# A change to a kernel

A Trainium2 kernel in raw Bass. Each change is traced through the code before it is run; then its result is given, and at the end why.

## The inputs

From the reference program:

~~~python
kernel_name = 'mk_gnn_preln_d1_gnn_r8_7d2c9c'
~~~

The reference program's inputs, by name, type and shape:

~~~text
x: float32 [6250, 128]
src: int32 [100000]
dst: int32 [100000]
edge_type_8: int32 [100000]
node_type_8: int32 [6250]
L0_gnn_Wk: float32 [2, 8, 128, 128]
L0_gnn_Wq: float32 [2, 8, 128, 128]
L0_gnn_Wv: float32 [2, 8, 128, 128]
L0_gnn_Wa: float32 [2, 8, 128, 128]
L0_gnn_pri: float32 [2, 8, 8]
L0_gnn_Watt: float32 [2, 8, 8, 16, 16]
L0_gnn_Wmsg: float32 [2, 8, 8, 16, 16]
L0_gnn_skip: float32 [2, 8]
L0_gnn_ln_g: float32 [2, 128]
L0_gnn_ln_b: float32 [2, 128]
L0_gnn_Wff: float32 [128, 128]
L0_gnn_bff: float32 [128]
~~~

## The kernel

This version passes the check below. Parts that the changes do not touch are left out, as marked.

~~~python
import concourse.bass as bass
from concourse import mybir
from contextlib import ExitStack
F32 = mybir.dt.float32
BF16 = mybir.dt.bfloat16
I32 = mybir.dt.int32
ALU = mybir.AluOpType
ACT = mybir.ActivationFunctionType
AX = mybir.AxisListType
P = 128
N = 6250
E = 100000
D = 128
H = 8
HS = D // H
TN = 8
R = 8
L = 2
NT = 50
NP = NT * P
G = 14
GH = G * H
B = 56
U = 4
T = B * G
EP = T * P
Q = 112
K7 = T // Q
W = K7 * P
NB = 16
BIG = 1e30
# ... lines 32 to 42 left out
def constants(nc, sb, sem):
    c = {}
    c["ident"] = sb("ident", [P, P])
    c["row"] = sb("row_iota", [P, P])
    c["before"] = sb("before", [P, P])
    c["ones"] = sb("ones", [P, P])
    c["tile_mask"] = sb("tile_mask", [GH, G])
    c["head_of_row"] = sb("head_of_row", [GH, H])
# ... lines 51 to 56 stand in the diff
        def _(pool):
# ... lines 58 to 64 stand in the diff
            g.affine_select(out=c["before"][:, :], in_=one[:, :], compare_op=ALU.is_ge, fill=0.0, base=-1,
                            pattern=[[1, P]], channel_multiplier=-1).then_inc(made, 1)
            g.affine_select(out=c["head_of_feature"][:, :], in_=one[0:H, :], compare_op=ALU.is_ge, fill=0.0,
# ... lines 68 to 81 stand in the diff
                                    c["ident"][0:GH, 0:GH].rearrange("p (g h) -> p h g", h=H),
                                    axis=AX.X, op=ALU.add).then_inc(copied, 1)
    return c
def edge_lists(nc, sem, dst, src, etype, edge_dst, edge_key, unsorted):
    full = E // W
    rest = E - full * W
    loaded, filled, keyed, stored, counted, summed = (sem(f"lists_{x}") for x in (
        "loaded", "filled", "keyed", "stored", "counted", "summed"))
    with ExitStack() as st:
        sb = lambda n, s, d=F32: st.enter_context(nc.sbuf_tensor(n, s, d))
        dsts, srcs, rels, prev = (sb(f"l_{x}", [Q, W], I32) for x in ("dst", "src", "rel", "prev"))
        lead = sb("l_lead", [1, 1], I32)
        falls, count, one = sb("l_falls", [Q, W]), sb("l_count", [Q, 1]), sb("l_one", [Q, 1])
        ps = st.enter_context(nc.psum_tensor("l_ps", [1, 1], F32))
# ... lines 96 to 131 left out
def edge_sort(nc, c, sem, edge_dst, edge_key, unsorted, slots):
    s = Signals(sem, "sort")
    C1, C2 = 10, 6
    with ExitStack() as st:
        sb = lambda n, sh, d=F32: st.enter_context(nc.sbuf_tensor(f"s_{n}", sh, d))
        dst, key = sb("dst", [P, T], I32), sb("key", [P, T], I32)
        dstf, number = sb("dstf", [P, T]), sb("number", [P, T])
        after, diag, same = sb("after", [P, P]), sb("diag", [P, P]), sb("same", [P, P])
        zero, count, run = sb("zero", [P, NT]), sb("count", [P, NT]), sb("run", [P, NT])
        col, rank, total, held, place = (sb(n, [P, 1]) for n in ("col", "rank", "total", "held", "place"))
        idx, key_c, to, to1 = (sb(n, [P, 1], I32) for n in ("idx", "key_c", "to", "to1"))
        ps = st.enter_context(nc.psum_tensor("s_ps", [P, P], F32))
# ... lines 144 to 150 left out
        with nc.Block() as block:
# ... lines 152 to 168 left out
                    def then(ins, wait=True):
                        k[0] += 1
                        ins.then_inc(s["dv"], 1)
                        if wait:
                            dve.wait_ge(s["dv"], at + k[0])
# ... lines 174 to 178 left out
                    then(v.tensor_tensor(after[:, :], after[:, :], c["ident"][:, :], ALU.subtract))
# ... lines 180 to 186 left out
                        then(v.tensor_scalar(diag[:, :], c["ident"][:, :], col[:, 0:1], None, ALU.mult))
# ... lines 188 to 220 left out
                    nc.tensor.matmul(ps1[:, :], c["before"][:, :], run[:, NT - 1:NT], start=True, stop=True).then_inc(s["pe"], 1)
            @block.gpsimd
            def _(pool):
                g = nc.gpsimd
                at = lambda ap: bass.IndirectOffsetOnAxis(ap=ap[:, 0:1], axis=0)
                def ready():
                    pool.sem_inc(s["go"], 1)
                with where_unsorted(pool):
# ... lines 229 to 241 left out
                    with pool.Fori(0, T) as t:
# ... lines 243 to 247 left out
                        g.indirect_dma_start(out=edge_dst.rearrange("(e o) -> e o", o=1), out_offset=at(to1), in_=idx[:, :],
                                             in_offset=None).then_inc(s["put"], 16)
                        g.indirect_dma_start(out=edge_key.rearrange("(e o) -> e o", o=1), out_offset=at(to), in_=key_c[:, :],
                                             in_offset=None).then_inc(s["put"], 16)
                        pool.wait_ge(s["put"], (t * 2 + T + 2) * 16)
                        ready()
                    pool.wait_ge(s["put"], 16 * 3 * T)
                    ready()
def edge_tables(nc, c, sem, x, ntype, edge_dst, edge_key, tab, scratch):
    s = Signals(sem, "tables")
    with ExitStack() as st:
        sb = lambda n, sh, d=F32: st.enter_context(nc.sbuf_tensor(n, sh, d))
        cur, prev, key, lo_i, hi_i = (sb(f"e_{n}", [Q, W], I32) for n in ("cur", "prev", "key", "lo_i", "hi_i"))
        start, cid, rank, keyf, lo, hi = (sb(f"e_{n}", [Q, W]) for n in ("start", "cid", "rank", "keyf", "lo", "hi"))
        base, w0 = sb("e_base", [Q, 1]), sb("e_w0", [Q, K7])
        w0_i = sb("e_w0_i", [Q, K7], I32)
# ... lines 264 to 273 stand in the diff
        xr = sb("e_xr", [P, NT, XW])
        ps_t = [st.enter_context(nc.psum_tensor(f"e_ps_t{u}", [P, K7 + 1, P], F32)) for u in range(2)]
        ps_h = st.enter_context(nc.psum_tensor("e_ps_h", [P, NT], F32))
        ps_s = st.enter_context(nc.psum_tensor("e_ps_s", [P, 256], F32))
# ... lines 278 to 284 stand in the diff
                sp.dma_start(cur[:, :], edge_dst[1:EP + 1].rearrange("(p w) -> p w", w=W)).then_inc(s["loaded"], 16)
                sp.dma_start(prev[:, :], edge_dst[0:EP].rearrange("(p w) -> p w", w=W)).then_inc(s["loaded"], 16)
                sp.dma_start(key[:, :], edge_key.rearrange("(p w) -> p w", w=W)).then_inc(s["loaded"], 16)
# ... lines 288 to 294 left out
                w0_d = scratch["w0"].rearrange("(b s) -> b s", s=NB)
                with nc.allow_non_contiguous_dma(reason="a few words, once"):
                    sp.dma_start(w0_d[:, 0:K7], w0_i[0:Q:2, :]).then_inc(s["stored"], 16)
                    sp.dma_start(w0_d[:, K7:G], w0_i[1:Q:2, :]).then_inc(s["stored"], 16)
                    sp.dma_start(w0_d[:, G:NB], w0_i[0:Q:2, 0:NB - G]).then_inc(s["stored"], 16)
# ... lines 300 to 306 stand in the diff
                rank_d = scratch["rank"].rearrange("(b g o e) -> g o b e", g=G, e=P, o=1)
                for g in range(G):
                    sp.dma_start(lrb[g * H:(g + 1) * H, :, :], rank_d[g].to_broadcast([H, B, P])).then_inc(s["lrb_in"], 16)
                sp.wait_ge(s["rows_in"], 48)
            @block.vector
            def _(dve):
                v = nc.vector
                n = [0]
                def did(ins):
                    ins.then_inc(s["dv"], 1)
                    n[0] += 1
                def then(ins):
                    did(ins)
                    dve.wait_ge(s["dv"], n[0])
# ... lines 321 to 329 left out
                then(v.tensor_scalar(cid[:, :], cid[:, :], ps_s[0:Q, 0:1], -1.0, ALU.add, ALU.add))
                c3 = cid[:, :].rearrange("p (k e) -> p k e", e=P)
                r3 = rank[:, :].rearrange("p (k e) -> p k e", e=P)
                s3 = start[:, :].rearrange("p (k e) -> p k e", e=P)
# ... lines 334 to 350 stand in the diff
                    v.tensor_tensor(hot_lo[u][:, :, :], row_b[:, :].rearrange("p (o e) -> p o e", o=1).to_broadcast([P, G, P]),
                                    lo_t[:, bass.ds(b * G, G)].rearrange("p (g o) -> p g o", o=1).to_broadcast([P, G, P]),
                                    ALU.is_equal).then_inc(s["hot"], 1)
# ... lines 354 to 358 left out
                dve.wait_ge(s["counted"], B + 1)
# ... lines 360 to 406 left out
            def _(act):
                def hots(b, u, i):
# ... lines 409 to 414 left out
                    nc.scalar.activation(hot_hi[u][:, :, :], off, ACT.Relu, bias=c["ones"][:, 0:1], scale=-1.0).then_inc(s["hot_hi"], 1)
# ... lines 416 to 421 left out
            def _(pool):
                g = nc.gpsimd
                g.memset(xr[:, :, :], 0.0).then_inc(s["filled"], 1)
# ... lines 425 to 430 stand in the diff
                        pool.wait_ge(s["hot_hi"], b - 1)
                    g.tensor_tensor(off_hi[u][:, :, :], row_b[:, 0:NT].rearrange("p (o e) -> p o e", o=1).to_broadcast([P, G, NT]),
                                    hi_t[:, bass.ds(b * G, G)].rearrange("p (g o) -> p g o", o=1).to_broadcast([P, G, NT]),
# ... lines 434 to 440 left out
                for i in range(NT):
                    g.indirect_dma_start(out=scratch["rows"][:, :], out_offset=bass.IndirectOffsetOnAxis(ap=compact[:, i:i + 1], axis=0),
                                         in_=xr[:, i, :], in_offset=None).then_inc(s["scattered"], 16)
                pool.wait_ge(s["scattered"], 16 * NT)
def node_stage(nc, c, s, put_out, spent, l, tab, scratch, acc, weights, out):
    q_out, h_out = ([s[f"{x}_out{u}"] for u in range(2)] if l < L else None for x in "qh")
    first, last = l == 0, l == L
    PAIRS = NT // 2
    P2 = 2 * P
    HALF_R = R * 2 * HS
# ... lines 451 to 454 left out
    with ExitStack() as st:
        sb = lambda n, sh, d=F32: st.enter_context(nc.sbuf_tensor(f"n{l}_{n}", sh, d))
        pb = lambda n, sh: st.enter_context(nc.psum_tensor(f"n{l}_{n}", sh, F32))
# ... lines 458 to 474 left out
        ids = [sb(f"ids{u}", [P, 1], I32) for u in range(2)]
        ps_turn = pb("ps_turn", [P, 2, 256])
        if not last:
# ... lines 478 to 484 left out
            ps_kv, ps_q, ps_rel = pb("ps_kv", [P, 2, P2]), pb("ps_q", [P, 2, 256]), pb("ps_rel", [P, 4, 2, HALF_R])
# ... lines 486 to 490 left out
        def over(engine, step):
            start, stop = 1, PAIRS - 4
            for p in range(-LIN, start):
                step(p, p % 2, p // 2)
            with engine.Fori(0, (stop - start) // 2) as i:
                for n in range(2):
                    step(i * 2 + (start + n), (start + n) % 2, i + (start + n) // 2)
            for p in range(stop, PAIRS):
                step(p, p % 2, p // 2)
        def real(p):
            return not isinstance(p, int) or 0 <= p < PAIRS
        def early(p, n):
            return isinstance(p, int) and p < n
        def pair(a, p):
            return a[:, bass.ds(p * 2, 2), :]
# ... lines 506 to 514 left out
        with nc.Block() as block:
# ... lines 516 to 519 left out
                def did(ins):
                    ins.then_inc(s["dv"], 1)
                    n[0] += 1
                def then(ins):
                    did(ins)
                    dve.wait_ge(s["dv"], n[0])
# ... lines 526 to 572 left out
                    def then(ins, wait=True):
                        k[0] += 1
                        ins.then_inc(s["norm"], 1)
                        if wait:
                            dve.wait_ge(s["norm"], p * NORM + k[0])
# ... lines 578 to 660 left out
                    load(xr[:, :, :], tiles(scratch["rows"]), s["rows"])
# ... lines 662 to 728 left out
                def turned(p, u):
                    act.wait_ge(s["turn"], p + 1)
                    if not early(p, 2):
                        act.wait_ge(s["y_ps"], p * 2 - 2)
                    a.activation(ht[u][:, :, :], ps_turn[:, 0, :].rearrange("p (t n) -> p t n", t=2), ACT.Copy).then_inc(s["ht"], 1)
# ... lines 734 to 771 left out
                def turn(p, u):
                    pe.wait_ge(s["norm"], (p + 1) * NORM)
                    if not early(p, 1):
                        pe.wait_ge(s["ht"], p)
                    for j in range(2):
                        ins = t_.transpose(ps_turn[:, 0, j * P:(j + 1) * P], final[u][:, j, :],
                                           c["ident"][:, :])
                    ins.then_inc(s["turn"], 1)
# ... lines 780 to 839 left out
            def _(pool):
# ... lines 841 to 843 left out
                def put(i, u, peeled=False):
# ... lines 845 to 852 left out
                    pool.sem_inc(s["go"], 1)
                    if last:
                        g.indirect_dma_start(out=out[:, :], out_offset=bass.IndirectOffsetOnAxis(ap=ids[u][:, :], axis=0),
                                             in_=y[u][:, :], in_offset=None, bounds_check=N - 1, oob_is_err=False).then_inc(put_out[u], 16)
                    else:
                        g.indirect_dma_start(out=scratch["kv"].rearrange("(n r) d -> n (r d)", r=R),
                                             out_offset=bass.IndirectOffsetOnAxis(ap=ids[u][:, :], axis=0),
                                             in_=kv[u][:, :, :, :].rearrange("p r a d -> p (r a d)"), in_offset=None).then_inc(put_out[u], 16)
                put(0, 0, True)
                put(0, 1, True)
                with pool.Fori(1, NT // 2) as i:
                    for u in range(2):
                        put(i, u)
                for u in range(2):
# ... lines 867 to 894 stand in the diff
        for_dve, for_act = pb("ps_dve", [P, 512]), pb("ps_act", [P, 512])
        score_t, ends_ps, into_ps = for_dve[0:GH, 0:P], for_dve[0:H, 128:128 + 2 * G], for_dve[0:GH, 160:161]
        exp_ps, scale_ps = for_act[:, 0:GH], for_act[:, 128:128 + G]
        def over(engine, body, after, count=B):
            for j in range(U):
                body(0, j, j)
            with engine.Fori(1, count // U) as i:
                for j in range(U):
                    body(i, j, i * U + j)
            if after:
                after()
        def in_flight(i, j, b):
            whole = isinstance(b, int)
            return tuple(None if whole and not 0 <= b - n < B else (b - n, (j - n) % U) for n in range(3))
        def early(b, n):
            return isinstance(b, int) and b < n
        def windows(engine, regs, b, g):
# ... lines 912 to 922 stand in the diff
                        sp.wait_ge(s["spread"], (b - 1) * NF)
# ... lines 924 to 976 stand in the diff
                                 axis=AX.X).then_inc(s["score"], 1)
                def own_maxima(b):
                    dve.wait_ge(s["score_t"], b + 1)
                    dve.wait_ge(s["seam"], b + 1)
                    v.tensor_tensor_scan(fwd[:, :], seam[:, 0:P], score_t, -BIG, ALU.add, ALU.max).then_inc(s["chain"], 1)
                    dve.wait_ge(s["chain"], b * CHAIN + 1)
                    v.tensor_tensor_scan(top[:, ::-1], seam[:, 1:P + 1][:, ::-1], fwd[:, ::-1], -BIG, ALU.add, ALU.max).then_inc(s["chain"], 1)
                    dve.wait_ge(s["chain"], b * CHAIN + 2)
                    v.tensor_tensor(ends[:, :, :], c["tile_mask"][:, :].rearrange("p (o g) -> p o g", o=1).to_broadcast([GH, 2, G]),
# ... lines 986 to 993 stand in the diff
                    v.tensor_tensor_scan(ca[:, 1:G + 1], tab["pass"][:, bass.ds(b * G, G)], ends_ps[:, G:2 * G],
                                         cb[:, G:G + 1], ALU.add, ALU.max).then_inc(s["chain"], 1)
                    dve.wait_ge(s["chain"], b * CHAIN + 4)
                    v.tensor_tensor(into[:, :], ca[:, 0:G], tab["new"][:, bass.ds(b * G, G)], ALU.add).then_inc(s["chain"], 1)
                    dve.wait_ge(s["chain"], b * CHAIN + 5)
                    v.tensor_tensor(top1[:, :], into[:, :], ends_ps[:, 0:G], ALU.max).then_inc(s["chain"], 1)
                    v.tensor_tensor(into_x[:, :, :], into[:, :].rearrange("p (g o) -> p g o", o=1).to_broadcast([H, G, H]),
                                    c["ident"][0:H, 0:H].rearrange("p (o h) -> p o h", o=1).to_broadcast([H, G, H]),
                                    ALU.mult).then_inc(s["carry"], 1)
                    dve.wait_ge(s["chain"], b * CHAIN + 6)
                    v.tensor_tensor(delta[:, :], into[:, :], top1[:, :], ALU.subtract).then_inc(s["scale"], 1)
                def shift(b):
                    dve.wait_ge(s["carry_ps"], b + 1)
                    v.tensor_tensor_scan(m[:, :], seam[:, 0:P], top[:, :], into_ps, ALU.add, ALU.max).then_inc(s["chain"], 1)
                    dve.wait_ge(s["chain"], b * CHAIN + 7)
# ... lines 1009 to 1043 stand in the diff
                over(dve, step, end, B - U)
                dve.wait_ge(s["column"], T)
            @block.scalar
# ... lines 1047 to 1071 stand in the diff
                    a.activation(seam[:, :], tab["seam"][:, bass.ds(b, 1), :].rearrange("p o e -> p (o e)"),
# ... lines 1073 to 1104 stand in the diff
                over(act, step, end)
# ... lines 1106 to 1177 stand in the diff
                over(pe, step, end)
CHAIN = 7
def gnn(nc: bass.Bass, x, src, dst, edge_type_8, node_type_8, Wk, Wq, Wv, Wa, pri, Watt, Wmsg, skip, ln_g, ln_b,
        Wff, bff, out):
    weights = dict(Wk=Wk, Wq=Wq, Wv=Wv, Wa=Wa, pri=pri, Watt=Watt, Wmsg=Wmsg, skip=skip, ln_g=ln_g, ln_b=ln_b,
# ... lines 1183 to 1196 stand in the diff
        tab["pass"] = sb("tile_pass_sb", [H, T], BF16)
        unsorted = sb("unsorted", [1, 1], I32)
        edge_lists(nc, sem, dst, src, edge_type_8, edge_dst, edge_key, unsorted)
        edge_sort(nc, c, sem, edge_dst, edge_key, unsorted, dram("dst_slots", [NP, 1]))
        edge_tables(nc, c, sem, x, node_type_8, edge_dst, edge_key, tab, scratch)
        acc = sb("acc", [P, 2, NP])
# ... lines 1203 to 1224 left out
~~~

## The check

Each version is built for the chip and then run in the instruction-level simulator with its race detector on. The run must end, and the outputs must be finite and agree with the reference within bounds. A version can fail by a data race, a semaphore race, a deadlock, NaN or inf, wrong values, a read of memory that it has not written, or a refusal by the build. The simulator fills memory that was never written with NaN and refuses most reads of bytes that still belong to an earlier tile.

## Change 1, to the kernel above

~~~diff
--- before.py
+++ after.py
@@ -51,6 +51,7 @@
     c["head_of_feature"] = sb("head_of_feature", [H, D])
     c["type_iota"] = sb("type_iota", [P, TN])
     c["type_iota_i"] = sb("type_iota_i", [P, P], I32)
+    c["number_i"], c["number"] = sb("number_i", [P, 1], I32), sb("number", [P, 1])
     made, copied = sem("constants_made"), sem("constants_copied")
     with nc.Block() as block:
         @block.gpsimd
@@ -58,7 +59,8 @@
             g = nc.gpsimd
             g.memset(c["ones"][:, :], 1.0).then_inc(made, 1)
             g.iota(c["type_iota_i"][:, :], [[1, P]], base=0, channel_multiplier=0).then_inc(made, 1)
-            pool.wait_ge(made, 2)
+            g.iota(c["number_i"][:, :], [[0, 1]], base=0, channel_multiplier=1).then_inc(made, 1)
+            pool.wait_ge(made, 3)
             one = c["ones"]
             g.affine_select(out=c["ident"][:, :], in_=one[:, :], compare_op=ALU.is_equal, fill=0.0, base=0,
                             pattern=[[1, P]], channel_multiplier=-1).then_inc(made, 1)
@@ -68,14 +70,15 @@
                             base=0, pattern=[[1, D]], channel_multiplier=-HS).then_inc(made, 1)
             g.affine_select(out=c["tile_mask"][:, :], in_=one[0:GH, 0:G], compare_op=ALU.is_ge, fill=0.0,
                             base=0, pattern=[[-H, G]], channel_multiplier=1).then_inc(made, 1)
-            pool.wait_ge(made, 6)
+            pool.wait_ge(made, 7)
             g.affine_select(out=c["head_of_feature"][:, :], in_=c["head_of_feature"][:, :], compare_op=ALU.is_ge,
                             fill=0.0, base=HS - 1, pattern=[[-1, D]], channel_multiplier=HS).then_inc(made, 1)
             g.affine_select(out=c["tile_mask"][:, :], in_=c["tile_mask"][:, :], compare_op=ALU.is_ge,
                             fill=0.0, base=H - 1, pattern=[[H, G]], channel_multiplier=-1).then_inc(made, 1)
         @block.vector
         def _(dve):
-            dve.wait_ge(made, 8)
+            dve.wait_ge(made, 9)
+            nc.vector.tensor_copy(c["number"][:, :], c["number_i"][:, :]).then_inc(copied, 1)
             nc.vector.tensor_copy(c["row"][:, :], c["type_iota_i"][:, :]).then_inc(copied, 1)
             nc.vector.tensor_copy(c["type_iota"][:, :], c["type_iota_i"][:, 0:TN]).then_inc(copied, 1)
             nc.vector.tensor_reduce(c["head_of_row"][:, :],
@@ -264,10 +267,12 @@
         new_f, pas_f = sb("e_new", [Q, K7], BF16), sb("e_pas", [Q, K7], BF16)
         lo_t, hi_t = sb("e_lo_t", [P, T], BF16), sb("e_hi_t", [P, T], BF16)
         row_b = sb("e_row_b", [P, P], BF16)
+        rank_b = sb("e_rank_b", [Q, W], BF16)
         hot_lo = [sb(f"e_hot_lo{u}", [P, G, P], BF16) for u in range(2)]
         hot_hi = [sb(f"e_hot_hi{u}", [P, G, NT], BF16) for u in range(2)]
         off_hi = [sb(f"e_off_hi{u}", [P, G, NT], BF16) for u in range(2)]
         zero_b = sb("e_zero_b", [P, P], BF16)
+        zero_rank = sb("e_zero_rank", [P, G], BF16)
         has, pre, tot, run, num, cf = (sb(f"e_{n}", [P, NT]) for n in ("has", "pre", "tot", "run", "num", "cf"))
         nt_i, n_i, compact = sb("e_nt_i", [P, NT], I32), sb("e_n_i", [P, NT], I32), sb("e_compact", [P, NT], I32)
         lrb = sb("e_lrb", [GH, B, P])
@@ -278,7 +283,7 @@
         full = N // P
         rest = N - full * P
         HALF = B // 2
-        tiles_of = lambda a: a[:, :].rearrange("p (q k) -> p k q", k=K7)
+        tiles_of = lambda a: a.rearrange("p (q k) -> p k q", k=K7)
         with nc.Block() as block:
             @block.sync
             def _(sp):
@@ -300,7 +305,11 @@
                 sp.dma_start(scratch["rank"].rearrange("(p w) -> p w", w=W), rank[:, :]).then_inc(s["stored"], 16)
                 sp.dma_start(scratch["new"].rearrange("(p w) -> p w", w=K7), new_f[:, :]).then_inc(s["stored"], 16)
                 sp.dma_start(scratch["pas"].rearrange("(p w) -> p w", w=K7), pas_f[:, :]).then_inc(s["stored"], 16)
-                sp.wait_ge(s["stored"], 96)
+                sp.wait_ge(s["rank16"], 1)
+                sp.wait_ge(s["pads"], 2)
+                sp.dma_start(scratch["rank16"][0:EP].rearrange("(p w) -> p w", w=W), rank_b[:, :]).then_inc(s["stored"], 16)
+                sp.dma_start(scratch["rank16"][EP:EP + G * P].rearrange("(p w) -> p w", w=G), zero_rank[:, :]).then_inc(s["stored"], 16)
+                sp.wait_ge(s["stored"], 128)
                 sp.dma_start(tab["w0"][:, :], scratch["w0"].rearrange("(p w) -> p w", p=1)).then_inc(s["rows_in"], 16)
                 for to, of in ((tab["new"], scratch["new"]), (tab["pass"], scratch["pas"])):
                     sp.dma_start(to[:, :], of.rearrange("(p w) -> p w", p=1).to_broadcast([H, T])).then_inc(s["rows_in"], 16)
@@ -334,17 +343,18 @@
                 did(v.tensor_copy(w0_i[:, :], c3[:, :, 0]))
                 then(v.tensor_tensor(r3, c3, c3[:, :, 0:1].to_broadcast([Q, K7, P]), ALU.subtract))
                 then(v.tensor_scalar(new_f[:, :], s3[:, :, 0], -BIG, None, ALU.mult))
+                v.tensor_copy(rank_b[:, :], rank[:, :]).then_inc(s["rank16"], 1)
                 did(v.scalar_tensor_tensor(out=pas_f[:, :], in0=r3[:, :, P - 1], scalar=-BIG, in1=new_f[:, :],
                                            op0=ALU.mult, op1=ALU.add))
                 then(v.tensor_copy(row_b[:, :], c["row"][:, :]))
                 dve.wait_ge(s["pe"], 2)
-                did(v.tensor_copy(tiles_of(tab["rank"]), ps_t[0][:, 0:K7, 0:Q]))
+                did(v.tensor_copy(tiles_of(tab["rank"][:, :]), ps_t[0][:, 0:K7, 0:Q]))
                 dve.wait_ge(s["pe"], 3)
-                did(v.tensor_copy(tiles_of(tab["key"]), ps_t[1][:, 0:K7, 0:Q]))
+                did(v.tensor_copy(tiles_of(tab["key"][:, 0:T]), ps_t[1][:, 0:K7, 0:Q]))
                 dve.wait_ge(s["pe"], 4)
-                did(v.tensor_copy(tiles_of(lo_t), ps_t[0][:, 0:K7, 0:Q]))
+                did(v.tensor_copy(tiles_of(lo_t[:, :]), ps_t[0][:, 0:K7, 0:Q]))
                 dve.wait_ge(s["pe"], 5)
-                then(v.tensor_copy(tiles_of(hi_t), ps_t[1][:, 0:K7, 0:Q]))
+                then(v.tensor_copy(tiles_of(hi_t[:, :]), ps_t[1][:, 0:K7, 0:Q]))
                 def hots(b, u, i):
                     if i is not None:
                         dve.wait_ge(s["counted"], b - 1)
@@ -425,6 +435,8 @@
                 g.memset(nt_i[:, :], 0).then_inc(s["filled"], 1)
                 g.memset(zero_b[:, :], 0.0).then_inc(s["filled"], 1)
                 g.iota(n_i[:, :], [[P, NT]], base=0, channel_multiplier=1).then_inc(s["filled"], 1)
+                g.memset(zero_rank[:, :], 0.0).then_inc(s["pads"], 1)
+                g.memset(tab["key"][:, T:T + U * G], 0).then_inc(s["pads"], 1)
                 pool.wait_ge(s["dv"], 17)
                 def offsets(b, u, i):
                     if i is not None:
@@ -867,28 +879,31 @@
                     pool.wait_ge(put_out[u], 8 * NT)
 def edge_stage(nc, c, s, rows_in, spent, l, tab, scratch, acc):
     q_in = [s[f"q_in{u}"] for u in range(2)]
+    ranks_in = [s[f"ranks_in{u}"] for u in range(2)]
     TP = G // 2
     EARLY = 8
     FOUR = 4
     NF = -(-G // FOUR)
+    AHEAD = 2 * U
     fours = [range(FOUR * k, min(G, FOUR * (k + 1))) for k in range(NF)]
     with ExitStack() as st:
         sb = lambda n, sh, d=F32: st.enter_context(nc.sbuf_tensor(f"g{l}_{n}", sh, d))
         pb = lambda n, sh: st.enter_context(nc.psum_tensor(f"g{l}_{n}", sh, F32))
-        ids = [sb(f"ids{j}", [P, G], I32) for j in range(U)]
+        ids = [sb(f"ids{u}", [P, U * G], I32) for u in range(2)]
         rows = [sb(f"rows{j}", [P, G, 2 * D]) for j in range(U)]
         qw = [sb(f"qw{u}", [P, G, D]) for u in range(2)]
+        rank_row = [sb(f"rank_row{u}", [P, G * P], BF16) for u in range(2)]
+        hot_t = [sb(f"hot_t{u}", [P, G, P]) for u in range(2)]
         hot = [sb(f"hot{j}", [P, G, P]) for j in range(U)]
-        hot_t = sb("hot_t", [P, G, P])
         score = sb("score", [P, G, H])
         fwd, top, m, shifted, exp_t = (sb(n, [GH, P]) for n in ("fwd", "top", "m", "shifted", "exp_t"))
+        exp_sb = [sb(f"exp_sb{u}", [P, GH]) for u in range(2)]
         ends = sb("ends", [GH, 2, G])
         carry = [sb(f"carry{u}", [H, G + 1]) for u in range(2)]
         into, top1, delta, grown = (sb(n, [H, G]) for n in ("into", "top1", "delta", "grown"))
         into_x = sb("into_x", [H, G, H])
         seam = sb("seam", [GH, P + 1], BF16)
         scale = [sb(f"scale{u}", [P, G]) for u in range(2)]
-        firsts = [sb(f"firsts{u}", [P, G, 2]) for u in range(2)]
         ps_q = [pb(f"ps_q{u}", [P, FOUR, D]) for u in range(2)]
         ps_hot = [pb(f"ps_hot{u}", [P, FOUR, P]) for u in range(2)]
         ps_sum = [pb(f"ps_sum{u}", [P, 2, 2, P]) for u in range(2)]
@@ -912,11 +927,16 @@
             if g % 4 == 0:
                 engine.reg_load(regs, tab["w0"][0:1, bass.ds(b * NB + g, 4)])
             return engine.snap(regs[g % 4], min_val=0, max_val=N)
+        def pair(k):
+            return range(2 * k, 2 * k + 2)
         with nc.Block() as block:
             @block.sync
             def _(sp):
                 spent.clear(sp)
                 regs = [sp.alloc_register(f"sp_window{l}_{k}") for k in range(4)]
+                rank_d = scratch["rank16"].rearrange("(b o w) -> b o w", o=1, w=G * P)
+                def ranks(b, u):
+                    sp.dma_start(rank_row[u][:, :], rank_d[bass.ds(b, 1), :, :].rearrange("b o w -> (b o) w").to_broadcast([P, G * P])).then_inc(ranks_in[u], 16)
                 def batch(i, j, b):
                     u = j % 2
                     if not early(b, 2):
@@ -924,53 +944,64 @@
                     for g in range(G):
                         w = windows(sp, regs, b, g)
                         sp.dma_start(qw[u][:, g, :], scratch["q"][bass.ds(w, P), :]).then_inc(q_in[u], 16)
+                    if not early(b, 1):
+                        sp.wait_ge(s["hot_t"], b)
+                    ranks(b + 1, 1 - u)
+                ranks(0, 0)
                 over(sp, batch, None)
             @block.gpsimd
             def _(pool):
                 g_ = nc.gpsimd
-                def batch(i, j, b):
-                    if not early(b, U):
-                        pool.wait_ge(s["sums"], (b - U + 1) * TP)
-                    g_.tensor_copy(ids[j][:, :], tab["key"][:, bass.ds(b * G, G)]).then_inc(s["ids"], 1)
-                    pool.wait_ge(s["ids"], b + 1)
-                    pool.sem_inc(s["go"], 1)
+                def number(first, u):
+                    g_.tensor_copy(ids[u][:, :], tab["key"][:, bass.ds(first * G, U * G)]).then_inc(s["ids"], 1)
+                def batch(b, j, half, turn):
                     for g in range(G):
+                        if g % FOUR == 0 and not early(b, U):
+                            pool.wait_ge(s["sums"], (b - U) * TP + min(TP, g // 2 + 2))
+                        if g == EARLY and j == U - 1:
+                            number(b + 1, 1 - half)
+                        if g == 0 and j == 0:
+                            pool.wait_ge(s["ids"], turn + 1)
+                        if g == 0:
+                            pool.sem_inc(s["go"], 1)
                         g_.indirect_dma_start(out=rows[j][:, g, :], out_offset=None, in_=scratch["kv"][:, :],
-                                              in_offset=bass.IndirectOffsetOnAxis(ap=ids[j][:, g:g + 1], axis=0)).then_inc(rows_in[2 * j + (g >= EARLY)], 16)
-                    if isinstance(b, int) and b == 0:
-                        g_.memset(acc[:, :, :], 0.0).then_inc(s["zeroed"], 1)
-                        for u in range(2):
-                            g_.memset(carry[u][:, :], -BIG).then_inc(s["zeroed"], 1)
-                over(pool, batch, None)
+                                              in_offset=bass.IndirectOffsetOnAxis(ap=ids[half][:, j * G + g:j * G + g + 1], axis=0)).then_inc(rows_in[2 * j + (g >= EARLY)], 16)
+                def eight(first, turn):
+                    for n in range(AHEAD):
+                        batch(first + n, n % U, n // U, turn + n // U)
+                number(0, 0)
+                eight(0, 0)
+                with pool.Fori(1, B // AHEAD) as i:
+                    eight(i * AHEAD, i * 2)
             @block.vector
             def _(dve):
                 v = nc.vector
                 regs = [dve.alloc_register(f"dve_window{l}_{k}") for k in range(4)]
-                def one_hot(b, j):
-                    if not early(b, U):
-                        dve.wait_ge(s["sums"], (b - U + 1) * TP)
-                    v.tensor_tensor(hot[j][:, :, :], c["row"][:, :].rearrange("p (o e) -> p o e", o=1).to_broadcast([P, G, P]),
-                                    tab["rank"][:, bass.ds(b * G, G)].rearrange("p (g o) -> p g o", o=1).to_broadcast([P, G, P]),
-                                    ALU.is_equal).then_inc(s["hot"], 1)
-                def columns(b, j, some):
-                    dve.wait_ge(s["copied"], b * G + some[-1] + 1)
-                    for g in some:
+                def one_hot(b, u, turn):
+                    dve.wait_ge(ranks_in[u], turn * 16)
+                    if not early(b, 2):
+                        dve.wait_ge(s["spread"], (b - 1) * NF)
+                        dve.wait_ge(s["turned_ps"], (b - 1) * NF)
+                    v.tensor_scalar(hot_t[u][:, :, :].rearrange("p g e -> p (g e)"), rank_row[u][:, :], c["number"][:, 0:1], None,
+                                    ALU.is_equal).then_inc(s["hot_t"], 1)
+                def columns(b, j, k):
+                    dve.wait_ge(s["copied"], b * G + 2 * k + 2)
+                    for g in pair(k):
                         w = windows(dve, regs, b, g)
                         if not (early(b, 1) and g == 0):
                             dve.wait_ge(s["column"], b * G + g)
                         at = acc[:, :, bass.ds(w, 1)]
-                        v.scalar_tensor_tensor(out=at, in0=at, scalar=scale[j % 2][:, g:g + 1], in1=firsts[j % 2][:, g, :].rearrange("p (a o) -> p a o", o=1),
+                        v.scalar_tensor_tensor(out=at, in0=at, scalar=scale[j % 2][:, g:g + 1], in1=ps_sum[(j * TP + k) % 2][:, g % 2, :, 0:1],
                                                op0=ALU.mult, op1=ALU.add).then_inc(s["column"], 1)
-                def products(i, j, b, some):
-                    for k in some:
-                        four = fours[k]
-                        if k == 0:
-                            dve.wait_ge(rows_in[2 * j], (i + 1) * 16 * EARLY)
-                        if k * FOUR == EARLY:
-                            dve.wait_ge(rows_in[2 * j + 1], (i + 1) * 16 * (G - EARLY))
-                        part = rows[j][:, four[0]:four[-1] + 1, 0:D]
-                        dve.wait_ge(s["spread"], b * NF + k + 1)
-                        v.tensor_tensor(part, part, ps_q[k % 2][:, 0:len(four), :], ALU.mult).then_inc(s["prod"], 1)
+                def products(i, j, b, k):
+                    four = fours[k]
+                    if k == 0:
+                        dve.wait_ge(rows_in[2 * j], (i + 1) * 16 * EARLY)
+                    if k * FOUR == EARLY:
+                        dve.wait_ge(rows_in[2 * j + 1], (i + 1) * 16 * (G - EARLY))
+                    part = rows[j][:, four[0]:four[-1] + 1, 0:D]
+                    dve.wait_ge(s["spread"], b * NF + k + 1)
+                    v.tensor_tensor(part, part, ps_q[k % 2][:, 0:len(four), :], ALU.mult).then_inc(s["prod"], 1)
                 def scores(j, b):
                     dve.wait_ge(s["prod"], b * NF + NF)
                     v.reduce_sum(score[:, :, :], rows[j][:, :, 0:D].rearrange("p g (h d) -> p g h d", h=H),
@@ -986,8 +1017,6 @@
                                     top[:, 0:P:P - 1].rearrange("p (a o) -> p a o", o=1).to_broadcast([GH, 2, G]),
                                     ALU.mult).then_inc(s["ends"], 1)
                 def carried(b, j):
-                    if early(b, 1):
-                        dve.wait_ge(s["zeroed"], 3)
                     dve.wait_ge(s["ends_ps"], b + 1)
                     ca, cb = carry[j % 2], carry[1 - j % 2]
                     v.tensor_copy(ca[:, 0:1], cb[:, G:G + 1]).then_inc(s["chain"], 1)
@@ -1009,35 +1038,51 @@
                     v.tensor_tensor(shifted[:, :], score_t, m[:, :], ALU.subtract).then_inc(s["shifted"], 1)
                 def messages(b, j):
                     dve.wait_ge(s["exp_sb"], b + 1)
-                    v.tensor_tensor(rows[j][:, :, D:2 * D], rows[j][:, :, D:2 * D], rows[j][:, :, 0:D], ALU.mult).then_inc(s["message"], 1)
+                    part = rows[j][:, :, D:2 * D].rearrange("p g (h d) -> p g h d", h=H)
+                    v.tensor_tensor(part, part, exp_ps.rearrange("p (g h o) -> p g h o", h=H, o=1).to_broadcast([P, G, H, HS]),
+                                    ALU.mult).then_inc(s["message"], 1)
                 def step(i, j, b):
                     new, mid, old = in_flight(i, j, b)
                     if mid:
                         own_maxima(mid[0])
-                    if new:
-                        products(i, j, b, [0])
+                    if old:
+                        columns(*old, 0)
+                    if new:
+                        products(i, j, b, 0)
                     if mid:
                         carried(*mid)
+                    if old:
+                        columns(*old, 1)
                     if new and in_flight(i, j + 1, b + 1)[0]:
-                        one_hot(b + 1, (j + 1) % U)
+                        one_hot(b + 1, (j + 1) % 2, i * 2 + (j + 1) // 2 + 1)
                     if mid:
                         shift(mid[0])
-                    if new:
-                        products(i, j, b, [1])
-                    if old:
-                        columns(*old, range(0, 4))
-                    if new:
-                        products(i, j, b, [2])
-                    if old:
-                        columns(*old, range(4, 8))
-                    if new:
-                        products(i, j, b, [3])
+                    if old:
+                        columns(*old, 2)
+                    if new:
+                        products(i, j, b, 1)
+                    if old:
+                        columns(*old, 3)
+                    if new:
+                        products(i, j, b, 2)
+                    if old:
+                        columns(*old, 4)
+                    if new:
+                        products(i, j, b, 3)
+                    if old:
+                        columns(*old, 5)
+                    if new:
                         scores(j, b)
                     if mid:
                         messages(*mid)
                     if old:
-                        columns(*old, range(8, G))
-                one_hot(0, 0)
+                        columns(*old, 6)
+                v.memset(acc[:, 0, :], 0.0).then_inc(s["zeroed"], 1)
+                v.memset(acc[:, 1, :], 0.0).then_inc(s["zeroed"], 1)
+                for u in range(2):
+                    v.memset(carry[u][:, :], -BIG).then_inc(s["zeroed"], 1)
+                one_hot(0, 0, 1)
+                dve.wait_ge(s["zeroed"], 4)
                 def end():
                     for n in range(U + 2):
                         step(B // U - 1, n, B - U + n)
@@ -1047,25 +1092,21 @@
             def _(act):
                 a = nc.scalar
                 regs = [act.alloc_register(f"act_window{l}_{k}") for k in range(4)]
-                def copies(b, j, some):
-                    for g in some:
+                def copies(b, j, k):
+                    for g in pair(k):
                         w = windows(act, regs, b, g)
-                        ps = ps_sum[(j * TP + g // 2) % 2]
                         if g % 2 == 0:
-                            act.wait_ge(s["sums"], b * TP + g // 2 + 1)
-                            a.activation(firsts[j % 2][:, g:g + 2, :].rearrange("p g (a o) -> p g a o", o=1),
-                                         ps[:, :, :, 0:1], ACT.Copy)
+                            act.wait_ge(s["sums"], b * TP + k + 1)
                         if early(b, 1) and g == 0:
-                            act.wait_ge(s["zeroed"], 3)
+                            act.wait_ge(s["zeroed"], 4)
                         else:
                             act.wait_ge(s["copied"], b * G + g)
-                        a.activation(acc[:, :, bass.ds(w + 1, P - 1)], ps[:, g % 2, :, 1:P],
+                        a.activation(acc[:, :, bass.ds(w + 1, P - 1)], ps_sum[(j * TP + k) % 2][:, g % 2, :, 1:P],
                                      ACT.Copy).then_inc(s["copied"], 1)
-                def turned(b, some):
-                    for k in some:
-                        four = fours[k]
-                        act.wait_ge(s["turned_ps"], b * NF + k + 1)
-                        a.activation(hot_t[:, four[0]:four[-1] + 1, :], ps_hot[k % 2][:, 0:len(four), :], ACT.Copy).then_inc(s["turned"], 1)
+                def turned(b, j, k):
+                    four = fours[k]
+                    act.wait_ge(s["turned_ps"], b * NF + k + 1)
+                    a.activation(hot[j][:, four[0]:four[-1] + 1, :], ps_hot[k % 2][:, 0:len(four), :], ACT.Copy).then_inc(s["turned"], 1)
                 def flags(b):
                     if not early(b, 1):
                         act.wait_ge(s["chain"], b * CHAIN)
@@ -1073,32 +1114,40 @@
                                  ACT.Copy).then_inc(s["seam"], 1)
                 def step(i, j, b):
                     new, mid, old = in_flight(i, j, b)
-                    if new:
-                        turned(b, range(0, 3))
-                    if old:
-                        copies(*old, range(0, 4))
+                    if old:
+                        copies(*old, 0)
+                    if new:
+                        turned(b, j, 0)
+                    if old:
+                        copies(*old, 1)
                     if mid:
                         act.wait_ge(s["scale"], mid[0] + 1)
                         a.activation(grown[:, :], delta[:, :], ACT.Exp).then_inc(s["scale_sb"], 1)
-                    if new:
-                        turned(b, [3])
-                    if old:
-                        copies(*old, range(4, 8))
+                    if old:
+                        copies(*old, 2)
                     if mid:
                         act.wait_ge(s["scale_ps"], mid[0] + 1)
                         a.activation(scale[mid[1] % 2][:, :], scale_ps, ACT.Copy).then_inc(s["scale_sb"], 1)
                         act.wait_ge(s["shifted"], mid[0] + 1)
                         a.activation(exp_t[:, :], shifted[:, :], ACT.Exp).then_inc(s["exp_t"], 1)
-                    if old:
-                        copies(*old, range(8, 10))
+                    if new:
+                        turned(b, j, 1)
+                    if old:
+                        copies(*old, 3)
                     if mid:
                         act.wait_ge(s["exp_ps"], mid[0] + 1)
-                        a.activation(rows[mid[1]][:, :, 0:D].rearrange("p g (h d) -> p g h d", h=H),
-                                     exp_ps.rearrange("p (g h o) -> p g h o", h=H, o=1).to_broadcast([P, G, H, HS]), ACT.Copy).then_inc(s["exp_sb"], 1)
-                    if old:
-                        copies(*old, range(10, G))
+                        a.activation(exp_sb[mid[1] % 2][:, :], exp_ps, ACT.Copy).then_inc(s["exp_sb"], 1)
+                    if old:
+                        copies(*old, 4)
+                    if new:
+                        turned(b, j, 2)
+                        turned(b, j, 3)
+                    if old:
+                        copies(*old, 5)
                     if new:
                         flags(b)
+                    if old:
+                        copies(*old, 6)
                 def end():
                     for n in range(2):
                         step(B // U, n, B + n)
@@ -1106,72 +1155,76 @@
             @block.tensor
             def _(pe):
                 t = nc.tensor
-                def sums(b, j, some):
-                    for g in some:
-                        if g == 0:
-                            pe.wait_ge(s["message"], b + 1)
-                        if g % 2 == 0 and not (early(b, 1) and g < 4):
-                            pe.wait_ge(s["copied"], b * G + g - 2)
-                        ps = ps_sum[(j * TP + g // 2) % 2]
+                def sums(b, j, k):
+                    if k == 0:
+                        pe.wait_ge(s["message"], b + 1)
+                        pe.wait_ge(s["turned"], (b + 1) * NF)
+                    if not (early(b, 1) and k < 2):
+                        pe.wait_ge(s["column"], b * G + 2 * k - 2)
+                    ps = ps_sum[(j * TP + k) % 2]
+                    for g in pair(k):
                         t.matmul(ps[:, g % 2, 0, :], rows[j][:, g, D:2 * D], hot[j][:, g, :], start=True, stop=True)
-                        ins = t.matmul(ps[:, g % 2, 1, :], rows[j][:, g, 0:D], hot[j][:, g, :], start=True, stop=True)
-                        if g % 2:
-                            ins.then_inc(s["sums"], 1)
-                def turn(b, j, some):
-                    for k in some:
-                        if k == 0:
-                            pe.wait_ge(s["hot"], b + 1)
-                        if not (early(b, 1) and k < 2):
-                            pe.wait_ge(s["turned"], b * NF + k - 1)
-                        for n, g in enumerate(fours[k]):
-                            ins = t.transpose(ps_hot[k % 2][:, n, :], hot[j][:, g, :], c["ident"][:, :])
-                        ins.then_inc(s["turned_ps"], 1)
-                def spread(i, j, b, some):
-                    for k in some:
-                        if k == 0:
-                            pe.wait_ge(q_in[j % 2], (i * 2 + j // 2 + 1) * 16 * G)
-                        pe.wait_ge(s["turned"], b * NF + k + 1)
-                        if not (early(b, 1) and k < 2):
-                            pe.wait_ge(s["prod"], b * NF + k - 1)
-                        for n, g in enumerate(fours[k]):
-                            ins = t.matmul(ps_q[k % 2][:, n, :], hot_t[:, g, :], qw[j % 2][:, g, :], start=True, stop=True)
-                        ins.then_inc(s["spread"], 1)
+                        ins = t.matmul(ps[:, g % 2, 1, :], exp_sb[j % 2][:, g * H:(g + 1) * H].rearrange("p (h o) -> p h o", o=1).to_broadcast([P, H, HS]),
+                                       hot[j][:, g, :], start=True, stop=True)
+                    ins.then_inc(s["sums"], 1)
+                def turn(b, j, k):
+                    if not (early(b, 1) and k < 2):
+                        pe.wait_ge(s["turned"], b * NF + k - 1)
+                    for n, g in enumerate(fours[k]):
+                        ins = t.transpose(ps_hot[k % 2][:, n, :], hot_t[j % 2][:, g, :], c["ident"][:, :])
+                    ins.then_inc(s["turned_ps"], 1)
+                def spread(i, j, b, k):
+                    if k == 0:
+                        pe.wait_ge(q_in[j % 2], (i * 2 + j // 2 + 1) * 16 * G)
+                        pe.wait_ge(s["hot_t"], b + 1)
+                    if not (early(b, 1) and k < 2):
+                        pe.wait_ge(s["prod"], b * NF + k - 1)
+                    for n, g in enumerate(fours[k]):
+                        ins = t.matmul(ps_q[k % 2][:, n, :], hot_t[j % 2][:, g, :], qw[j % 2][:, g, :], start=True, stop=True)
+                    ins.then_inc(s["spread"], 1)
                 def step(i, j, b):
                     new, mid, old = in_flight(i, j, b)
-                    if new:
-                        turn(b, j, [0, 1])
                     if mid:
                         pe.wait_ge(s["score"], mid[0] + 1)
                         t.transpose(score_t, score[:, :, :].rearrange("p g h -> p (g h)"), c["ident"][:, :]).then_inc(s["score_t"], 1)
                     if new:
-                        spread(i, j, b, [0])
-                        turn(b, j, [2])
-                    if old:
-                        sums(*old, range(0, 4))
+                        spread(i, j, b, 0)
+                    if old:
+                        sums(*old, 0)
+                    if new:
+                        turn(b, j, 0)
                     if mid:
                         pe.wait_ge(s["ends"], mid[0] + 1)
                         t.matmul(ends_ps, c["head_of_row"][:, :], ends[:, :, :].rearrange("p a g -> p (a g)"), start=True, stop=True).then_inc(s["ends_ps"], 1)
-                    if new:
-                        turn(b, j, [3])
-                        spread(i, j, b, [1])
-                    if old:
-                        sums(*old, range(4, 8))
+                    if old:
+                        sums(*old, 1)
+                    if new:
+                        spread(i, j, b, 1)
                     if mid:
                         pe.wait_ge(s["carry"], mid[0] + 1)
                         t.matmul(into_ps, into_x[:, :, :].rearrange("p g h -> p (g h)"), c["ones"][0:H, 0:1], start=True, stop=True).then_inc(s["carry_ps"], 1)
                         pe.wait_ge(s["scale_sb"], mid[0] * 2 + 1)
                         t.matmul(scale_ps, c["head_of_feature"][:, :], grown[:, :], start=True, stop=True).then_inc(s["scale_ps"], 1)
-                    if new:
-                        spread(i, j, b, [2])
-                    if old:
-                        sums(*old, range(8, 10))
-                    if new:
-                        spread(i, j, b, [3])
+                    if old:
+                        sums(*old, 2)
+                    if new:
+                        turn(b, j, 1)
+                        spread(i, j, b, 2)
+                    if old:
+                        sums(*old, 3)
                     if mid:
                         pe.wait_ge(s["exp_t"], mid[0] + 1)
                         t.transpose(exp_ps, exp_t[:, :], c["ident"][0:GH, 0:GH]).then_inc(s["exp_ps"], 1)
-                    if old:
-                        sums(*old, range(10, G))
+                    if new:
+                        turn(b, j, 2)
+                        spread(i, j, b, 3)
+                    if old:
+                        sums(*old, 4)
+                    if new:
+                        turn(b, j, 3)
+                    if old:
+                        sums(*old, 5)
+                        sums(*old, 6)
                 def end():
                     for n in range(2):
                         step(B // U, n, B + n)
@@ -1183,14 +1236,14 @@
                    Wff=Wff, bff=bff)
     dram = lambda n, sh, d=F32: nc.dram_tensor(n, sh, d, kind="Internal").ap()
     edge_dst, edge_key = dram("edge_dst", [EP + 1], I32), dram("edge_key", [EP], I32)
-    scratch = dict(w0=dram("window_starts", [B * NB], I32), rank=dram("edge_rank", [EP]), new=dram("tile_new", [T], BF16),
+    scratch = dict(w0=dram("window_starts", [B * NB], I32), rank=dram("edge_rank", [EP]), rank16=dram("edge_rank16", [EP + G * P], BF16), new=dram("tile_new", [T], BF16),
                    pas=dram("tile_pass", [T], BF16), type=dram("node_type_row", [NP], BF16), rows=dram("node_rows", [NP, XW]), h=dram("node_h", [NP, D]),
                    q=dram("node_q", [NP, D]), kv=dram("node_kv", [NP * R, 2 * D]))
     with ExitStack() as st:
         sb = lambda n, s, d=F32: st.enter_context(nc.sbuf_tensor(n, s, d))
         sem = lambda n: st.enter_context(nc.semaphore(n))
         c = constants(nc, sb, sem)
-        tab = dict(key=sb("edge_key_sb", [P, T], I32), rank=sb("edge_rank_sb", [P, T]),
+        tab = dict(key=sb("edge_key_sb", [P, T + U * G], I32), rank=sb("edge_rank_sb", [P, T]),
                    seam=sb("seam_flags", [GH, B, P + 1], BF16),
                    w0=sb("window_starts_sb", [1, B * NB], I32), new=sb("tile_new_sb", [H, T], BF16),
                    id=sb("node_id", [P, NT], I32), type=sb("node_type", [P, NT, TN]))
~~~

### Trace

1. The hunks in order.
- `constants`: `number_i` and `number`; `made` thresholds become 3, 7, 9.
- `edge_tables` buffers: `rank_b`, `zero_rank`; `tiles_of` now takes an AP.
- `edge_tables` sync: two stores to `rank16`, `stored` 96 to 128, waits on `rank16` and `pads`.
- `edge_tables` vector and pool: the `rank_b` copy; memsets of `zero_rank` and the tail of `tab["key"]`.
- `edge_stage` buffers: `ids` x2 [P,56], `rank_row` x2, `hot_t` x2, `exp_sb` x2; `firsts` gone.
- `edge_stage` sync: `ranks` prefetch on `ranks_in`.
- Pool: `number`, groups of eight batches, finer `sums` waits, memsets moved away.
- DVE, ACT, PE: new interleaving, `columns` reads PSUM, `messages` reads `exp_ps`, `sums` reads `exp_sb`.
- `gnn`: `rank16` of EP+G*P, `key` of T+U*G.

2. Constants. `ones`, iota and `number_i` make 3. Four selects make 7, two more make 9. DVE waits for 9 before reading `number_i`. The counts agree.

3. Tables. Stores are three w0, rank, new, pas, and two rank16: 8*16 = 128. `rank_b` is copied after the `then` on `new_f`, so `rank` is complete. Its increment goes to `rank16`, not `dv`, so `pool.wait_ge(s["dv"], 17)` keeps its count. `pads` reaches 2 from pool instructions placed before that wait. Ranks inside a tile are at most 127, exact in BF16. The pad AP is 1792 = 128*14 elements.

4. Space, in bytes.
- Constants 3200.
- Tables: key 3360, rank 3136, seam 14448, w0 3584, new and pass 3136, id 200, type 1600, unsorted 4 = 29468. `acc` is 51200. Persistent: 83868.
- Edge stage: ids 448, rows 57344, qw 14336, rank_row 7168, hot_t 14336, hot 28672, score 448, five rows 2560, exp_sb 896, the rest (112+120+224+448+258+112) 1274 = 127482.
- Total 211350, against 208 KiB = 212992, the Trainium skill's SBUF page giving about 208 KiB usable. It fits with about 1,500 left, unless the omitted lines allocate more. PSUM is 2+2+2+2 = 8 banks.

5. Pool. Batch 0 waits `ids` >= 1; batch 4 has turn 1 and waits 2; in the loop i=1 gives batch 8, turn 2, wait 3. Can `number(8, 0)` at b=7, g=8 overwrite ids still read by batch 3's gathers? The pool has waited `sums` >= 3*7+6, and those sums follow `message`, which follows both `rows_in` waits. The gathers have landed. Row reuse: g=0 waits two pairs (tiles 0 to 3), g=4 four, g=8 six, g=12 min(7,8)=7. The last `number(56, ...)` reads columns 784 to 839, which `pads` filled. Closed.

6. Rank rows and one-hots. At b, sync waits `hot_t` >= b and then writes buffer (b+1)%2, last read by one_hot(b-1). Turns: b=0 waits 16, b=1 waits 16, b=2 waits 32, b=4 (j=3) waits 48, all matching the loads per parity. `hot_t[u]` is rewritten for b only after `spread` and `turned_ps` reach (b-1)*4, the last readers of b-2. The BF16 row against an FP32 [P,1] scalar is a legal operand pair for VectorE.

7. Does the new interleaving cycle? In step b PE's `spread(b,0)` needs one_hot(b), from DVE step b-1. `sums(b-2,k)` needs `column` (b-2)*14+2k-2, which is pair k-2. DVE pair k needs ACT's copies of pair k. `turn(b,1)` needs turned(b-1,3), `turn(b,2)` needs turned(b,0), `turn(b,3)` needs turned(b,1), and ACT issues that before `copies(...,3)`. `spread(b,2)` needs product 0 and `spread(b,3)` product 1; both come earlier in DVE's list. ACT's `flags(b)` needs chain b*7, complete after shift(b-1). No cycle appears, and the drain steps contain subsets of this.

8. PSUM. `ps_sum` bank k%2 is read by ACT, then by DVE after `copied` >= 2k+2, then rewritten after `column` >= 2k-2, the end of pair k-2. Engines alternate without overlap. `exp_ps` is read by ACT first, then by DVE after `exp_sb`. PE rewrites that bank for b after `sums(b-1,0)` has waited `message` >= b. No bank conflict remains.

9. `exp_sb` reuse: ACT has passed the `sums` wait of batch b-2's last pair in `copies` before writing b's copy, and that wait covers PE's reads. `hot[j]` likewise: ACT has waited for the sums of b-4. The stationary operand with a zero step keeps partitions in dim 0 and covers 8*16 = 128 columns. `acc` and `carry` memsets give `zeroed` 4, awaited by DVE and ACT.

10. The last prefetch. `over(sp, batch, None)` ends at b=55, u=1: it waits `hot_t` >= 55 and issues `ranks(56, 0)`. `ranks_in0` then receives loads for b=0,2,...,56, 29 of them, up to 464. Does anything wait for 464? DVE's largest wait on it is batch 54: i=13, j=1, turn 26+1+1 = 28, value 448. In `end`, n=3 finds `in_flight(13, 4, 56)[0]` None, so no one_hot(56). Sync has no wait after the loop. The 29th DMA is never awaited.

11. Does something else close it? Every other DMA family ends with a wait: `put_out` at 8*NT, `scattered` at 16*NT, `rows_in` at 48; q_in and the edge stage's `rows_in` are consumed to their last load. The DMA page says that only the full completion increment shows that data has landed, and that sharing a queue does not order it. The pad of `rank16` makes the source defined but gives no completion. Whether the Block exit or `Signals.clear` waits on DMA traffic is not shown by the printed code.

12. Consequences after layer 0. The following node stage receives spent semaphores for clearing, as `spent.clear(sp)` does here; an outstanding +16 on `ranks_in0` is unordered with such a clear. A late increment would let one_hot(0) start early. The same DMA also writes `rank_row[0]`, whose bytes later stages reuse. The clear stands at the head of a stage and comes before most reuse of the bytes.

13. Weighing. Counts, pads, PSUM sharing and the cross-engine order hold. The one open place is the overrun `ranks(56, 0)`: unordered on every schedule by the printed lines, though in time it very likely lands two batches before the stage ends. The forecast is a semaphore race at the clearing or reuse of `ranks_in0`, with a data race on `rank_row[0]` second. A pass remains possible if the stage exit orders DMAs.

Verdict before the run: it fails with a semaphore race (chance of passing: 42 in 100).

### Result

The version was refused by the build.

~~~text
AssertionError: matmul: the stationary operand (lhsT) lowers to [[112, 128], [1, 8], [0, 16]], which must be a [K, M] pattern with exactly one free dimension (got 3 dims including the partition dim); slice or rearrange lhsT so its free dims merge (the compiler back end: "RHS AP can only have one free dimension")
  line 1231, in _: over(pe, step, end)
  line 915, in over: body(0, j, j)
  line 1193, in step: sums(*old, 0)
  line 1167, in sums: ins = t.matmul(ps[:, g % 2, 1, :], exp_sb[j % 2][:, g * H:(g + 1) * H].rearrange("p (h o) -> p h o", o=1).to_broadcast([P, H, HS]),
~~~

## Trying a fix

The message says that `lhsT` lowers to `[[112, 128], [1, 8], [0, 16]]`. The 112 is the row length `GH` of `exp_sb`, 128 its partitions, 8 the heads at step 1, and 16 the repeats of `HS` at step 0. Steps 1 and 0 cannot merge into one free dimension, so the 128 columns that step 9 counted do not make a legal stationary operand. The change's second matmul in `sums` sets this off; its other stationary operands are plain slices. One repair is to supply 128 stored columns per tile. Two wider buffers would take 14336 bytes, more than is free. The key half of `rows[j]` is spent after `scores`, so ACT can expand `exp_ps` there, while `messages` keeps reading PSUM.

~~~diff
--- before.py
+++ after.py
@@ -898,5 +898,4 @@
         score = sb("score", [P, G, H])
         fwd, top, m, shifted, exp_t = (sb(n, [GH, P]) for n in ("fwd", "top", "m", "shifted", "exp_t"))
-        exp_sb = [sb(f"exp_sb{u}", [P, GH]) for u in range(2)]
         ends = sb("ends", [GH, 2, G])
         carry = [sb(f"carry{u}", [H, G + 1]) for u in range(2)]
@@ -1137,5 +1136,6 @@
                     if mid:
                         act.wait_ge(s["exp_ps"], mid[0] + 1)
-                        a.activation(exp_sb[mid[1] % 2][:, :], exp_ps, ACT.Copy).then_inc(s["exp_sb"], 1)
+                        a.activation(rows[mid[1]][:, :, 0:D].rearrange("p g (h d) -> p g h d", h=H),
+                                     exp_ps.rearrange("p (g h o) -> p g h o", h=H, o=1).to_broadcast([P, G, H, HS]), ACT.Copy).then_inc(s["exp_sb"], 1)
                     if old:
                         copies(*old, 4)
@@ -1165,6 +1165,5 @@
                     for g in pair(k):
                         t.matmul(ps[:, g % 2, 0, :], rows[j][:, g, D:2 * D], hot[j][:, g, :], start=True, stop=True)
-                        ins = t.matmul(ps[:, g % 2, 1, :], exp_sb[j % 2][:, g * H:(g + 1) * H].rearrange("p (h o) -> p h o", o=1).to_broadcast([P, H, HS]),
-                                       hot[j][:, g, :], start=True, stop=True)
+                        ins = t.matmul(ps[:, g % 2, 1, :], rows[j][:, g, 0:D], hot[j][:, g, :], start=True, stop=True)
                     ins.then_inc(s["sums"], 1)
                 def turn(b, j, k):
~~~

`rows[j][:, g, 0:D]` has one free dimension of 128. ACT writes it after `exp_ps`, which follows `score`; `sums` reads it behind `message`, which waited for `exp_sb`; the gathers reuse it only behind `sums`. No count changes and 896 bytes come free. The main risk is what the refusal hid: the prefetch `ranks(56, 0)` that nothing printed awaits, and which may race with the clearing of `ranks_in0` or with reuse of `rank_row[0]`. Chance of passing: 50 in 100.

The patched version failed with a data race.

~~~text
RaceCondition: Single-core race (core 0)
WRITE(n1_bd0) without proper synchronization with prior op WRITE(g0_rank_row0) that updates edges_ranks_in0 to 464, but this WRITE only waited on edges_ranks_in0 >= 448. The prior op is SDMA packets on HWDGE queue of SP (qSPDynamicHW) engines 0,1,2,3,4,5,6,7,8,9,10,11,12,13,14,15 (#962 on engine 0).
Prior Instruction I-3058 :  SP DMACopy out=[dt.bfloat16@g0_rank_row0_set:[[1792, 128], [1, 1792]], R64[SP_bcreg0_lo:SP_bcreg0_hi]] in=[dt.bfloat16@edge_rank16_set:R[SP_tmp_3056][[0, 128], [1, 1792]], R64[SP_bcreg0_lo:SP_bcreg0_hi]] queue=qSPDynamicHW mode=Copy oob_is_err=True cce_op=AluOpType.bypass single_packet=False ant_dge_precooked=True  update:S[edges_ranks_in0]+=16
Current Instruction I-8807 : DVE Memset out=[dt.float32@n1_bd0_set:[[256, 128], [1, 256]]] mode=Const constant=0  update:S[nodes_built]++1
~~~

### A second try, on top of the first

The build now accepts the kernel, so the first cause was right and its fault is gone; the overrun of step 10, which the refusal hid, shows. The prior write fills `g0_rank_row0` and takes `ranks_in0` to 464, the 29th load for b=0,2,...,56. DVE waits at most 28*16 = 448, for batch 54, before the memset of `n1_bd0`, whose bytes evidently overlap that row. The change's `ranks(b + 1, 1 - u)` issues `ranks(56, 0)` at b=55 and nothing waits for it. SP must wait for 464 after its loop, before the Block ends. Pool likewise has a last `number` that nothing waits for: `number` runs once ahead and once at b=3,7,...,55, so `ids` reaches 15, while the largest wait is 14. A wait for `B // U + 1` covers it.

~~~diff
--- before.py
+++ after.py
@@ -949,4 +949,5 @@
                 ranks(0, 0)
                 over(sp, batch, None)
+                sp.wait_ge(ranks_in[0], (B // 2 + 1) * 16)
             @block.gpsimd
             def _(pool):
@@ -973,4 +974,5 @@
                 with pool.Fori(1, B // AHEAD) as i:
                     eight(i * AHEAD, i * 2)
+                pool.wait_ge(s["ids"], B // U + 1)
             @block.vector
             def _(dve):
~~~

The wait for 464 holds SP inside the Block until `ranks(56, 0)` has landed, and the Block's end should carry that order to DVE's memset, as the closing wait on `rows_in` does in `edge_tables`. Both counts are reached by operations already issued, so neither wait can deadlock. No memory or instruction in the loops changes. What remains is a further race in the new interleaving, or wrong values, that the run had not reached. Chance of passing: 81 in 100.

The patched version passed the check.

The pass confirms that the wait for 464 orders `ranks(56, 0)` before the memset; it was not run on a chip. The unused last load and the last `number` stay in the program; the waits only order them. That the Block's end carries SP's wait to DVE is not shown by the printed lines, and the pass bears it out. Leaving out the last prefetch would also do for the load. The first try takes back one part of the change, the compact `exp_sb` operand. "Its other stationary operands are plain slices" holds only for the lines that the change adds: `score` and `into_x`, which it leaves as they were, are rearranged, but their free dimensions merge.

## Why change 1 failed

The deciding rule is the builder's: without `perf_mode=DoubleRow`, a stationary operand must have exactly one free dimension after the partitions, once the free dimensions that can merge have merged. The parent kernel kept to it by expanding the exponentials into `rows` on ACT before PE read them.

The second fault is one of completion. The Trainium skill's DMA page says that data has landed only once the full increment has arrived, so an SP load that no wait covers is unordered with a later write to its bytes. The parent had no `rank_row` and no such prefetch, and its q loads were all consumed.

The first fault never reaches a chip, because the build refuses the version.

On a chip. The build refuses this version, so no program exists and nothing reaches a chip.

The trace in hindsight. Step 9 stopped short. It wrote "The stationary operand with a zero step keeps partitions in dim 0 and covers 8*16 = 128 columns". Both counts are true, but they were taken as legality; whether the free dimensions merge was not asked. The printed code gave hints: `score` and `into_x` are flattened with `rearrange` before they go to PE, and the removed ACT line paid for a full expansion into `rows` before the matmul.

Step 10 found the unawaited prefetch, and the run after the first try bore it out. Step 13 put a semaphore race on `ranks_in0` first and a data race on `rank_row[0]` second; the run reported the second. Its sentence "The one open place is the overrun `ranks(56, 0)`" was false, since the build refused the stationary operand first. Step 5 wrote "Closed" for the ids after checking which columns the last `number` reads.

Step 8 also named the wrong bank for half the batches: the index is `(j * TP + k) % 2` with `TP` = 7, so it is k%2 only for even j. The bank still alternates from pair to pair across batches, so the waits it cites hold.

To carry over. When a change feeds a matmul's stationary operand from a broadcast or rearranged view, write out its [step, count] list and check that everything after the partition dimension merges into one free dimension. A correct column count does not show it. When a loop prefetches one turn ahead, find the wait that covers its last load.
